# A change to a kernel

A Trainium2 kernel in raw Bass. Each change is traced through the code before it is run; then its result is given, and at the end why.

## The inputs

The reference program's inputs, by name, type and shape:

~~~text
x: float32 [4, 512, 128]
cond_1024: float32 [4, 128]
ctx_1024: float32 [4, 77, 128]
L0_xcond_attn1_wq: float32 [128, 1024]
L0_xcond_attn1_wk: float32 [128, 1024]
L0_xcond_attn1_wv: float32 [128, 1024]
L0_xcond_attn1_wo: float32 [1024, 128]
L0_xcond_attn1_bo: float32 [128]
L0_xcond_attn2_wq: float32 [128, 1024]
L0_xcond_attn2_wk: float32 [128, 1024]
L0_xcond_attn2_wv: float32 [128, 1024]
L0_xcond_attn2_wo: float32 [1024, 128]
L0_xcond_attn2_bo: float32 [128]
L0_xcond_ff_w1: float32 [128, 1024]
L0_xcond_ff_b1: float32 [1024]
L0_xcond_ff_w2: float32 [512, 128]
L0_xcond_ff_b2: float32 [128]
L0_xcond_norm1_w: float32 [128, 256]
L0_xcond_norm1_b: float32 [256]
L0_xcond_norm2_w: float32 [128, 256]
L0_xcond_norm2_b: float32 [256]
L0_xcond_norm3_w: float32 [128, 256]
L0_xcond_norm3_b: float32 [256]
L0_ffn_ln_g: float32 [128]
L0_ffn_ln_b: float32 [128]
L0_ffn_Wq: float32 [128, 1024]
L0_ffn_Wk: float32 [128, 1024]
L0_ffn_Wv: float32 [128, 1024]
L0_ffn_q_scale: float32 [16, 1, 64]
L0_ffn_k_scale: float32 [16, 1, 64]
L0_ffn_Wo: float32 [1024, 128]
L0_ffn_gate_w: float32 [128, 8]
L0_ffn_gate_b: float32 [8]
L0_ffn_w1: float32 [8, 128, 512]
L0_ffn_b1: float32 [8, 512]
L0_ffn_w2: float32 [8, 512, 128]
L0_ffn_b2: float32 [8, 128]
L1_xcond_W: float32 [128, 128]
L1_xcond_kernel: float32 [256, 384]
L1_xcond_recurrent_kernel: float32 [128, 384]
L1_xcond_bias: float32 [384]
L1_ffn_gate_w: float32 [8, 128]
L1_ffn_w1: float32 [8, 128, 512]
L1_ffn_w2: float32 [8, 512, 128]
~~~

## The kernel

This version passes the check below. Parts that the changes do not touch are left out, as marked.

~~~python
import math
from contextlib import ExitStack
import concourse.bass as bass
from concourse import mybir
F32 = mybir.dt.float32
BF16 = mybir.dt.bfloat16
U32 = mybir.dt.uint32
ALU = mybir.AluOpType
ACT = mybir.ActivationFunctionType
AX = mybir.AxisListType
P = 128
B = 4
S = 512
# ... lines 14 to 17 left out
HD = 64
E = 8
FC = 4
# ... lines 21 to 101 left out
def wait_positive(eng, sem, n):
    if not isinstance(n, int) or n > 0:
        eng.wait_ge(sem, n)
# ... lines 105 to 107 left out
def attention(nc, spent, name, h_cols, y, wqkv, wo, weights, ident, out_bias=None, masks=None, norm=None, q_scale=1.0, on_pool=None, then=None):
    causal = masks is not None
    U = 2 * NT
    def tile(n):
        return NT - 1 - n
# ... lines 113 to 118 left out
    with ExitStack() as ctx:
# ... lines 120 to 138 left out
        if norm is not None:
            ones_half, qk_gain, eps_l2 = norm
            sq, rnorm = sb("sq", [P, 2, S]), sb("rnorm", [P, 2, S])
            s_sq, s_ss, s_ln, s_rn = sem("sq"), sem("ss"), sem("ln"), sem("rn")
# ... lines 143 to 167 left out
        def _(pe):
# ... lines 169 to 179 left out
            def square_sums(it):
                wait_positive(pe, s_exp, it * U)
                for i in range(2):
                    wait_positive(pe, s_sq, it * 2 + i + 1)
                    for j in range(2):
                        half = slice(HD * j, HD * j + HD)
                        last = pe.matmul(sc[2 + i][half, :], ones_half[half, half], sq[half, i, :], start=True, stop=True,
# ... lines 187 to 277 left out
        def _(act):
            act.preload_act_table_set("natural_log_exp_and_others")
            def take_qk(it):
# ... lines 281 to 285 left out
                else:
                    for i, projected in enumerate((s_pq, s_pk)):
                        wait_positive(act, projected, it + 1)
                        act.activation(sq[:, i, :], sc[i][:], ACT.Square).then_inc(s_sq, 1)
# ... lines 290 to 429 left out
def first_causal(nc, spent, name, h_cols, y, wqkv, wo, weights, ident, masks, norm, q_scale, kc, vc):
# ... lines 431 to 435 left out
    with ExitStack() as ctx:
# ... lines 437 to 450 left out
        sq, rnorm = sb("sq", [P, 2, S]), sb("rnorm", [P, 2, S])
        s_pq, s_pv, s_sq, s_ss, s_ln, s_rn, s_qe, s_ke, s_ve = (
            sem(n) for n in ("pq", "pv", "sq", "ss", "ln", "rn", "qe", "ke", "ve"))
# ... lines 454 to 466 left out
        def _(pe):
# ... lines 468 to 477 left out
            def square_sums(it, i):
                pe.wait_ge(s_sq, it * 2 + i + 1)
                wait_positive(pe, s_ln, it * 2 + i)
                for j in range(2):
                    half = slice(HD * j, HD * j + HD)
                    last = pe.matmul(ss[half, :], ones_half[half, half], sq[half, i, :], start=True, stop=True,
                                     tile_position=(HD * j, HD * j))
                last.then_inc(s_ss, 1)
            def scores(it, j):
# ... lines 487 to 489 left out
                half = slice(HD * j, HD * j + HD)
                for b in range(B):
                    pe.matmul(sc[j][:, place(b)], q_sb[half, place(b)], kc[half, it, b, 0:P], start=b == 0, stop=False, skip_group_check=True)
# ... lines 493 to 501 left out
            def values(it):
# ... lines 503 to 505 left out
                for b in range(B):
                    for j in range(2):
                        half = slice(HD * j, HD * j + HD)
                        last = pe.matmul(ot[half, place(b)], vc[:, it, b, 0, half], probs_t[:, j, place(b)], start=True, stop=True,
# ... lines 510 to 544 left out
        def _(act):
            act.preload_act_table_set("natural_log_exp_and_others")
            def squares(it):
                for i in range(2):
                    act.wait_ge(s_pq, it * 2 + i + 1)
                    wait_positive(act, s_ss, (it - 1) * 2 + i + 1)
                    act.activation(sq[:, i, :], qk[i][:], ACT.Square).then_inc(s_sq, 1)
# ... lines 552 to 645 left out
def context_attention(nc, spent, name, h_cols, y, keys, outs, s_outs, ident, out_bias, then, ahead, x, x_bias):
# ... lines 647 to 650 left out
    with ExitStack() as ctx:
# ... lines 652 to 684 left out
        def _(pe):
            def scores(i):
                for half in range(2):
                    u = 2 * i + half
                    wait_positive(pe, s_shift, u - 1)
                    for k in range(2):
                        h = half * H // 2 + k * H // 4
# ... lines 692 to 830 left out
def feed_forward(nc, spent, h_cols, x, y, weights):
    with ExitStack() as ctx:
# ... lines 833 to 838 left out
        w1_sb, b1_sb, w2_sb, s_w = weights
        gate, hidden = sb("gate", [P, 2, S]), sb("hidden", [P, FC, S])
        up, gt, down = [pb("up0"), pb("up1")], [pb("gt0"), pb("gt1")], pb("down")
        s_up, s_gelu, s_hid, s_down, s_y, s_y0 = (sem(n) for n in ("up", "gelu", "hid", "down", "y", "y0"))
        block = ctx.enter_context(nc.Block())
        @block.tensor
        def _(pe):
            pe.sem_inc(s_down, 1)
            pe.wait_ge(s_w, 48)
            with pe.Fori(0, B) as b:
                for f in range(FC):
                    pe.wait_ge(s_hid, b * FC + max(f - 1, 0) + 1)
                    pe.matmul(up[f % 2][:], w1_sb[:, f * P:(f + 1) * P], h_cols[:, bass.ds(b * S, S)],
                              start=True, stop=True)
                    pe.matmul(gt[f % 2][:], w1_sb[:, (FC + f) * P:(FC + f + 1) * P], h_cols[:, bass.ds(b * S, S)],
                              start=True, stop=True).then_inc(s_up, 1)
                pe.wait_ge(s_y, b + 1)
                for f in range(FC):
                    pe.wait_ge(s_hid, b * FC + f + 2)
                    for j in range(NT):
                        last = pe.matmul(down[:, j * P:(j + 1) * P], hidden[:, f, j * P:(j + 1) * P], w2_sb[:, f, :],
                                         start=f == 0 and j == 0, stop=f == FC - 1, skip_group_check=True)
                last.then_inc(s_down, 1)
        @block.scalar
        def _(act):
            act.wait_ge(s_w, 48)
            with act.Fori(0, B) as b:
                for f in range(FC):
                    act.wait_ge(s_up, b * FC + f + 1)
                    if f >= 2:
                        act.wait_ge(s_hid, b * FC + f)
# ... lines 870 to 872 left out
        def _(dve):
            dve.sem_inc(s_hid, 1)
            dve.sem_inc(s_y, 1)
            dve.wait_ge(s_w, 48)
            with dve.Fori(0, B) as b:
                for f in range(FC):
                    dve.wait_ge(s_gelu, b * FC + f + 1)
                    if f == 0:
                        dve.wait_ge(s_down, b + 1)
                    dve.scalar_tensor_tensor(out=hidden[:, f, :], in0=up[f % 2][:], scalar=b1_sb[:, f:f + 1],
                                             in1=gate[:, f % 2, :], op0=ALU.add, op1=ALU.mult).then_inc(s_hid, 1)
# ... lines 884 to 886 left out
                dve.wait_ge(s_down, b + 2)
                dve.tensor_tensor(out, out, down[:].rearrange("p (t d) -> p t d", d=P), ALU.add).then_inc(s_y, 1)
def first_experts(nc, spent, name, h_cols, acc, gates, w1, w2, weights):
    w1_sb, w2_sb, b1_sb, s_w, s_b1 = weights
    RING = len(s_w)
    with ExitStack() as ctx:
# ... lines 893 to 897 left out
        up, down = [pb("up0"), pb("up1")], [pb("down0"), pb("down1")]
        s_up, s_gelu, s_down, s_acc = sem("up"), sem("gelu"), sem("down"), sem("acc")
# ... lines 900 to 902 left out
        def _(sp):
            for e in range(RING, E):
                sp.wait_ge(s_down, e - RING + 1)
                sp.dma_start(w1_sb[:, e % RING, :], w1[e]).then_inc(s_w[e % RING], 16)
                sp.dma_start(w2_sb[:, e % RING, :, :], w2[e]).then_inc(s_w[e % RING], 16)
        @block.tensor
        def _(pe):
            def first_product(e):
                pe.wait_ge(s_w[e % RING], 32 * (e // RING + 1))
                for f in range(FC):
                    n = e * FC + f
                    wait_positive(pe, s_gelu, n - 1)
                    pe.matmul(up[n % 2][:], w1_sb[:, e % RING, f * P:(f + 1) * P], tokens, start=True, stop=True).then_inc(s_up, 1)
            def second_product(e):
                wait_positive(pe, s_acc, e - 1)
                for f in range(FC):
                    pe.wait_ge(s_gelu, e * FC + f + 1)
                    for j in range(B):
                        last = pe.matmul(down[e % 2][:, j * P:(j + 1) * P], hidden[:, e % 2, f, j * P:(j + 1) * P], w2_sb[:, e % RING, f, :],
                                         start=f == 0 and j == 0, stop=f == FC - 1, skip_group_check=True)
                last.then_inc(s_down, 1)
# ... lines 924 to 929 left out
        def _(act):
            act.wait_ge(s_b1, 16)
            for n in range(E * FC):
                e, f = divmod(n, FC)
                act.wait_ge(s_up, n + 1)
                wait_positive(act, s_down, e - 1)
                act.activation(hidden[:, e % 2, f, :], up[n % 2][:], ACT.Gelu_apprx_tanh, bias=b1_sb[:, e, f:f + 1]).then_inc(s_gelu, 1)
        @block.vector
        def _(dve):
            for e in range(E):
                dve.wait_ge(s_down, e + 1)
                wait_positive(dve, s_acc, e)
                for j in range(B):
                    at = j * HEAD * E + e
                    last = dve.scalar_tensor_tensor(out=acc[:, j * NT, :], in0=down[e % 2][:, j * P:(j + 1) * P],
                                                    scalar=gates[:, at:at + 1], in1=acc[:, j * NT, :], op0=ALU.mult, op1=ALU.add)
                last.then_inc(s_acc, 1)
def best_experts(nc, name, h_cols, h_rows, x, gw, ident, numbers, known, scratch, w1, w2, out, s_out):
    UNITS, RING = E * B, 8
    with ExitStack() as ctx:
# ... lines 950 to 963 left out
        w1_sb, w2_sb = sb("w1_sb", [P, 2, FC * P]), sb("w2_sb", [P, 2, FC, P])
        fetched, tokens = sb("fetched", [P, RING, P]), sb("tokens", [P, 2, TOPK])
        hidden, result = sb("hidden", [P, 2, FC, TOPK]), sb("result", [TOPK, RING, P])
        turned, up, down, sums = ([pb(f"{n}{k}") for k in range(2)] for n in ("turned", "up", "down", "sums"))
        s_w, s_fetch = [sem(f"w{k}") for k in range(2)], [sem(f"fetch{k}") for k in range(RING)]
        s_added = [sem(f"added{k}") for k in range(B // 2)]
        (s_copy, s_fill, s_lg, s_step, s_exp, s_tiles, s_tp, s_best, s_places, s_float, s_lists, s_merge, s_slots, s_turn, s_tokens, s_up, s_gelu,
         s_down, s_result, s_numbers, s_spread, s_sums, s_summed) = (
            sem(n) for n in ("copy", "fill", "lg", "step", "exp", "tiles", "tp", "best", "places", "float", "lists", "merge", "slots", "turn", "tokens",
                             "up", "gelu", "down", "result", "numbers", "spread", "sums", "summed"))
# ... lines 974 to 980 left out
        def _(sp):
# ... lines 982 to 984 left out
            for e in range(E):
                wait_positive(sp, s_down, (e - 1) * B)
                sp.dma_start(w1_sb[:, e % 2, :], w1[e]).then_inc(s_w[e % 2], 16)
                sp.dma_start(w2_sb[:, e % 2, :, :], w2[e]).then_inc(s_w[e % 2], 16)
# ... lines 989 to 1018 left out
        def _(pe):
# ... lines 1020 to 1026 left out
            def first_product(i, e, b):
# ... lines 1028 to 1030 left out
                for f in range(FC):
                    last = pe.matmul(up[i % 2][:, f * P:(f + 1) * P], w1_sb[:, e % 2, f * P:(f + 1) * P], tokens[:, i % 2, :],
                                     start=True, stop=True)
                last.then_inc(s_up, 1)
            def second_product(i, e, b):
                pe.wait_ge(s_gelu, i + 1)
                wait_positive(pe, s_result, i - 1)
                for f in range(FC):
                    last = pe.matmul(down[i % 2][:, 0:P], hidden[:, i % 2, f, :], w2_sb[:, e % 2, f, :], start=f == 0, stop=f == FC - 1)
                last.then_inc(s_down, 1)
            pe.wait_ge(s_fill, 1)
            for b in range(B):
                last = pe.matmul(down[1][:, b * E:(b + 1) * E], h_cols[:, (b + 1) * S - P:(b + 1) * S], gw, start=True, stop=True)
            last.then_inc(s_lg, 1)
            pe.wait_ge(s_tiles, 1)
            pe.transpose(up[0][0:UNITS, 0:P], probs[:].rearrange("p b e -> p (b e)"), ident).then_inc(s_tp, 1)
# ... lines 1047 to 1050 left out
            pe.transpose(down[0][:, 0:UNITS], best[:], ident[0:UNITS, 0:UNITS]).then_inc(s_lists, 1)
            pe.wait_ge(s_float, 1)
            pe.transpose(down[1][:, 0:UNITS], places_f[:], ident[0:UNITS, 0:UNITS]).then_inc(s_lists, 1)
# ... lines 1054 to 1075 left out
        def _(act):
            act.wait_ge(s_step, 2)
            act.activation(expd[:], shifted[:], ACT.Exp).then_inc(s_exp, 1)
            for i, e, b in units:
                act.wait_ge(s_up, i + 1)
                wait_positive(act, s_down, i - 1)
                act.activation(hidden[:, i % 2, :, :], up[i % 2][:].rearrange("p (f k) -> p f k", k=P), ACT.Gelu).then_inc(s_gelu, 1)
        @block.vector
        def _(dve):
            def spread_of(x):
                return x[:].rearrange("p (t a) -> p t a", a=1).broadcast_to([P, B, E])
            def take_tokens(i, e, b):
                dve.wait_ge(s_turn, i + 1)
                wait_positive(dve, s_up, i - 1)
                dve.tensor_copy(tokens[:, i % 2, :], turned[i % 2][:, 0:P]).then_inc(s_tokens, 1)
            def take_result(i, e, b):
                dve.wait_ge(s_down, i + 1)
# ... lines 1093 to 1096 left out
                dve.tensor_scalar(result[:, i % RING, :], down[i % 2][:, 0:P], slot_gate[:, b * E + e:b * E + e + 1], None, ALU.mult)\
# ... lines 1098 to 1106 left out
            logits = down[1][:, 0:UNITS].rearrange("p (t e) -> p t e", e=E)
# ... lines 1108 to 1117 left out
            dve.tensor_copy(ranked[0][:], up[0][0:UNITS, 0:P]).then_inc(s_step, 1)
# ... lines 1119 to 1130 left out
            dve.tensor_tensor(worse[:], known_gate[:], down[0][:, 0:UNITS], ALU.is_lt).then_inc(s_merge, 1)
            dve.tensor_tensor(slot_gate[:], known_gate[:], down[0][:, 0:UNITS], ALU.max).then_inc(s_slots, 1)
            dve.wait_ge(s_lists, 2)
            dve.scalar_tensor_tensor(out=change[:], in0=down[1][:, 0:UNITS], scalar=float(S - P), in1=known_token[:],
# ... lines 1135 to 1156 left out
def gating(nc, name, h_cols, gates, gw, gb_rows, ident, acc, b2, per=NT):
    NTT = B * per
    with ExitStack() as ctx:
# ... lines 1160 to 1193 left out
        def _(dve):
# ... lines 1195 to 1220 left out
            for b in range(B):
                dve.tensor_copy(acc[:, b * NT:b * NT + per, :], tp[b][:, 0:per * P].rearrange("p (t d) -> p t d", d=P))
# ... lines 1223 to 1247 left out
def recurrence(nc, x_t, score_w, gate_w, h_w, x_w, h0_t, spare, x_products, later):
    with ExitStack() as ctx:
# ... lines 1250 to 1254 left out
            return ctx.enter_context(nc.semaphore(f"gru_{n}"))
        def tile(n, *shape):
            return ctx.enter_context(nc.sbuf_tensor(f"bg_{n}", [P, *shape], F32))
        def late_sem(n):
            return ctx.enter_context(nc.semaphore(f"bg_{n}"))
        h0, states = sb("h0", B), sb("states", 2 * 3 * B)
        p_t = sb("p_t", 3 * B)
        negmax, rtotal = sb("negmax", 1), sb("rtotal", 1)
        own = sb("own", 5 * 64)
        pre_r, th_r, c_in = sb("pre_r", 32), sb("th_r", 64), sb("c_in", 64)
        c_and_z, pre_z = own[:, 193:320:2], own[:, 257:320:2]
        x_in = spare[:, 0:2 * CHUNK * P].rearrange("p (k t g) -> p k t g", k=2, t=CHUNK)
        x_rows = spare[:, 2 * CHUNK * P:2 * CHUNK * P + 4 * P].rearrange("p (c g) -> p c g", c=4)
        th_z, th_z_t, cand, factors, terms = sb("th_z", 32), sb("th_z_t", 32), sb("cand", 32), sb("factors", 3 * B), sb("terms", 96)
        signs = sb("signs", 2 * B)
        fill = sb("fill", 2 * P, BF16)
        ps_sr, ps_tc, ps_ox = pb("ps_sr"), pb("ps_tc"), pb("ps_ox")
        ps_s, ps_r, ps_total = ps_sr[:, 0:CTX + 1], ps_sr[:, P:P + GATE_C], ps_sr[:, P + 32:P + 33]
        ps_t, ps_cz = ps_tc[:, 0:3 * B], ps_tc[:, P:P + 64]
        ps_own, ps_x = ps_ox[:, 0:P], ps_ox[:, P:4 * P]
        (s_init, s_load, s_table, s_score, s_turnedmm, s_ownmm, s_rmm, s_czmm, s_max, s_exp, s_rt, s_own, s_prer, s_thr, s_precz,
         s_thz, s_cin, s_cand, s_tz, s_onez, s_tc, s_h, s_olds, s_hist, s_xmm, s_xrow, s_xout) = (
            sem(n) for n in ("init", "load", "table", "score", "turnedmm", "ownmm", "rmm", "czmm", "max", "exp", "rt", "own",
                             "prer", "thr", "precz", "thz", "cin", "cand", "tz", "onez", "tc", "h", "olds", "hist", "xmm", "xrow", "xout"))
        s_xin = [sem(f"xin{i}") for i in range(2)]
        h_cols, x, y, g_rows, b_rows, gain, bias, ident = (later[n] for n in (
            "h_cols", "x", "y", "g_rows", "b_rows", "gain", "bias", "ident"))
        w1, b1, w2, wqkv, wo, kc, vc, masks, qk_gain, gw, gb_rows, b2 = (later[n] for n in (
            "w1", "b1", "w2", "wqkv", "wo", "kc", "vc", "masks", "qk_gain", "gate_w", "gate_b_rows", "b2"))
# ... lines 1284 to 1294 stand in the diff
        logits, shifted, expd, gate = (tile(n, B, E) for n in ("logits", "shifted", "expd", "gate"))
        LISTS, UNITS, ROUNDS = NT - 1, E * B, TOPK // 8
        choice_probs, choice_shifted = (sq[:, 0, LISTS * UNITS * i:LISTS * UNITS * (i + 1)].rearrange("p (t e) -> p t e", e=E) for i in range(2))
        choice_top, choice_sum, choice_rsum = (sq[:, 1, LISTS * B * i:LISTS * B * (i + 1)] for i in range(3))
        ranked = [u[0:UNITS, i, 0:LISTS * P] for i in range(2)]
        best, best_up, places_up = (hid[0:UNITS, 0, TOPK * i:TOPK * (i + 1)] for i in range(3))
        places = ctx.enter_context(nc.sbuf_tensor("bg_places", [UNITS, TOPK], U32))
        s_hturn, s_hadd, s_jcols, s_clogits, s_cstep, s_cexp, s_cturn, s_cbest, s_cplaces, s_crev, s_clists, s_ctaken = (
            late_sem(n) for n in ("hturn", "hadd", "jcols", "clogits", "cstep", "cexp", "cturn", "cbest", "cplaces", "crev", "clists", "ctaken"))
        known_gate, known_token = later["known"]
        top, gsum, rgsum = (tile(n, B) for n in ("top", "gsum", "rgsum"))
        gates_t = ctx.enter_context(nc.sbuf_tensor("bg_gates_t", [E, B * P], F32))
        s_stat, s_aggr, s_rstd, s_norm, s_gain, s_shift, s_x, s_turn, s_cols, s_xt = (
            late_sem(n) for n in ("stat", "aggr", "rstd", "norm", "gain", "shift", "x", "turn", "cols", "xt"))
        s_lg, s_gstep, s_gexp, s_gate, s_gt, s_gte, s_b2, s_y = (
            late_sem(n) for n in ("lg", "gstep", "gexp", "gate", "gt", "gte", "b2", "y"))
        wa_sb, wo_sb = tile("wa", 2, 3, P), tile("wo", 2, P)
        qk_sq, ss, rn, rows = tile("qk_sq", 4, HD), tile("ss", 4), tile("rn", 4), tile("rows", 2 * P)
        q_sb, k_own, v_own = tile("q", P), tile("k_own", P), tile("v_own", 4, P)
        probs, o_sb = tile("probs", 2, S), tile("o", P)
        amax, asum, arsum, q_gain10, inverse = tile("amax", 2), tile("asum", 2), tile("arsum", 2), tile("q_gain10", NP), tile("inverse", 1)
        s_wa, s_wo = ([late_sem(f"{n}{i}") for i in range(2)] for n in ("wa", "wo"))
        (s_pj, s_asq, s_ss, s_av, s_rn, s_rows, s_qkt, s_aq, s_asc, s_amax, s_aexp, s_art, s_apn, s_apt, s_apte, s_val, s_oe, s_awo, s_add) = (
            late_sem(n) for n in ("pj", "asq", "ss", "av", "rn", "rows", "qkt", "aq", "asc", "amax", "aexp", "art", "apn", "apt", "apte",
                                  "val", "oe", "awo", "add"))
        block = ctx.enter_context(nc.Block())
        n_init = 15
        history = x_t
        C, U = E * FC, NP * B
# ... lines 1324 to 1330 left out
        ATTENTION, GATING, EXPERTS = {1: 0}, {}, {}
        for g in (1, 2, 3):
            if g > 1:
                ATTENTION[g] = EXPERTS[g - 1] + C + (2 if PACE[g] == 2 else 1)
            GATING[g] = ATTENTION[g] + PACE[g] * (U - 1) + (9 if PACE[g] == 2 else 13)
            EXPERTS[g] = GATING[g] + 5
        ADDING = 8
        NORMS = [(g, n) for g in (1, 2, 3) for n in "ghi"]
        FIRST = {n: {"g": GATING[n[0]], "h": EXPERTS[n[0]] + C + 5, "i": EXPERTS[n[0]] + C + {1: 12, 2: 13, 3: 11}[n[0]]}[n[1]] for n in NORMS}
        tokens = h_cols.rearrange("p (b s) -> p b s", s=S)
        HISTORY = {g: FIRST[3, "i"] + 8 + 9 * g for g in range(LISTS)}
        for g in HISTORY:
            NORMS.append((g, "j"))
            FIRST[g, "j"] = HISTORY[g] + 2
        CHOICE = FIRST[LISTS - 1, "j"] + 6
        ROUND = CHOICE + 9
        REVERSE = ROUND + 3 * ROUNDS
        TURN = REVERSE + 9
        def state(t):
            at = t % 2 * 3 * B
            return states[:, at + 2:at + 3 * B:3]
        def own_tiles(of, g):
            return of[:].rearrange("p (b t) d -> p b t d", t=NT)[:, :, g, :]
        def source(norm):
            return own_tiles(x if norm[1] in "ij" else y, norm[0])
        def normed(norm):
            return own_tiles(y, norm[0]) if norm[1] == "j" else xn[:]
        def history_at(t, first):
            for g, at in HISTORY.items():
                if t == at + first:
                    yield g
        def round_at(t, step):
            r, rest = divmod(t - ROUND, 3)
            return [r] if rest == step and 0 <= r < ROUNDS else []
# ... lines 1365 to 1371 stand in the diff
                if 0 <= t - at - first < C:
                    yield g, t - at - first, (g - 1) * C + t - at - first
        def units_at(t, stage):
            for g, at in ATTENTION.items():
                n, rest = divmod(t - at - STAGES[PACE[g]][stage], PACE[g])
                if rest == 0 and 0 <= n < U:
                    yield g, n, (g - 1) * U + n
        BULK = {0: 0, **{g: FIRST[g, "i"] + 5 for g in (1, 2, 3)}}
        def bulk_at(t):
            for g, at in BULK.items():
                if 0 <= t - at < B:
                    yield g, t - at, g * B + t - at
        def from_rows(t):
            return t % P >= CHUNK
        def last_of_pair(m, stage):
# ... lines 1387 to 1393 stand in the diff
                    yield at, norm
        def gating_at(t, first):
            for at, g in enumerate(GATING):
                if t == GATING[g] + first:
                    yield at, g
        def experts_at(t, first):
            for g, at in EXPERTS.items():
                e, rest = divmod(t - at - first, FC)
                if rest == 0 and 0 <= e < E:
                    yield g, e, (g - 1) * E + e
        @block.sync
        def _(sp):
            def load_expert(m):
                wait_positive(sp, s_down, FC * (m - RING + 1))
                sp.dma_start(w1_sb[:, m % RING, :], w1[m % E]).then_inc(s_w[m % RING], 16)
                sp.dma_start(w2_sb[:, m % RING, :, :], w2[m % E]).then_inc(s_w[m % RING], 16)
            def load_projections(m):
                wait_positive(sp, s_pj, (m - 1) * B)
                sp.dma_start(wa_sb[:, m % 2, :, :], wqkv[m % NP]).then_inc(s_wa[m % 2], 16)
            def load_out(m):
                wait_positive(sp, s_awo, (m - 1) * B)
                sp.dma_start(wo_sb[:, m % 2, :], wo[m % NP]).then_inc(s_wo[m % 2], 16)
            def store_rows(g, b, n):
                sp.wait_ge(s_xrow, n + 1)
                sp.dma_start(x_products[g * P + CHUNK:(g + 1) * P, b, :], x_rows[0:P - CHUNK, :, :].rearrange("p c g -> p (c g)")).then_inc(s_xout, 16)
            def load_rows(k):
                sp.wait_ge(s_xout, 16 * B * (k * CHUNK // P + 1))
                sp.wait_ge(s_own, (k - 1) * CHUNK)
                for b in range(B):
# ... lines 1423 to 1425 left out
            sp.dma_start(b1_sb[:], b1.rearrange("e p n -> p e n")).then_inc(s_b1, 16)
# ... lines 1427 to 1445 left out
                        load_expert(m)
        @block.tensor
        def _(pe):
            def fill_in(n, bank):
                pe.matmul(bank[:, 2 * P:2 * P + n], fill[:, 0:P], fill[:, 0:n], start=True, stop=True)
            def gate_products(bank, lo, hi):
                for k in range(3):
                    for c in range(4):
                        last = pe.matmul(bank[32 * c:32 * c + B, 0:hi - lo], p_t[:, B * k:B * k + B],
                                         gate_w[:, k, GATE_ALL * c + lo:GATE_ALL * c + hi], start=k == 0, stop=k == 2,
                                         tile_position=(0, 32 * c))
                return last
            taken = turned = 0
            def up(g, n, m):
                e, f = m // FC, n % FC
                wait_positive(pe, s_bu, m)
                if n == 0:
                    pe.wait_ge(s_rows, g * U)
                    pe.wait_ge(s_av, g * U)
                    pe.wait_ge(s_cols, g)
                pe.wait_ge(s_w[e % RING], 32 * (e // RING + 1))
                pe.matmul(bk_in[:], w1_sb[:, e % RING, f * P:(f + 1) * P], tokens[:, :, g * P:(g + 1) * P], start=True, stop=True)\
                  .then_inc(s_up, 1)
            def down(g, n, m, of):
                e, f = m // FC, n % FC
                pe.wait_ge(s_hid, 2 * (m + 1))
                if f == 0:
                    wait_positive(pe, s_acc, (e - 1) * B)
                    pe.wait_ge(s_aexp, 2 * g * U)
# ... lines 1475 to 1484 stand in the diff
                wait_positive(pe, s_rows, m)
                wait_positive(pe, s_av, m)
                wait_positive(pe, s_bu, (g - 1) * C)
                pe.wait_ge(s_wa[at % 2], 16 * (at // 2 + 1))
                pe.matmul(bk_in[:, 0:3 * P], tokens[:, b, g * P:(g + 1) * P], wa_sb[:, at % 2, :, :].rearrange("p t n -> p (t n)"),
                          start=True, stop=True).then_inc(s_pj, 1)
            def turn_qk(g, n, m):
                pe.wait_ge(s_rows, m + 1)
                wait_positive(pe, s_aq, m)
                wait_positive(pe, s_add, max(m - 2, (g - 1) * U))
                wait_positive(pe, s_hid, 2 * (g - 1) * C)
                for i in range(2):
                    last = pe.transpose(qk_turned[:, i * P:(i + 1) * P], rows[:, i * P:(i + 1) * P], ident)
                last.then_inc(s_qkt, 1)
            def scores(g, n, m):
                pair, b = divmod(n, B)
                cached = min(g + 1, 3) * P
                pe.wait_ge(s_aq, m + 1)
                wait_positive(pe, s_aexp, 2 * m)
                wait_positive(pe, s_acc, (g - 1) * E * B)
                for j in range(2):
                    half = slice(HD * j, HD * j + HD)
                    pe.matmul(bk_pair[j][:, 0:cached], q_sb[half, :], kc[half, pair, b, 0:cached], start=True, stop=False, skip_group_check=True)
                if g == 3:
                    for j in range(2):
                        half = slice(HD * j, HD * j + HD)
                        pe.matmul(bk_pair[j][:, 3 * P:S], q_sb[half, :], k_own[half, :], start=False, stop=False, skip_group_check=True)
                for j in range(2):
                    pe.matmul(bk_pair[j][:, g * P:(g + 1) * P], masks[0], masks[1], start=False, stop=True, skip_group_check=True)\
                      .then_inc(s_asc, 1)
            def turn_probs(g, n, m, j):
# ... lines 1516 to 1519 left out
                for kt in range(g + 1):
                    last = pe.transpose(bk_turn[:, kt * P:(kt + 1) * P], probs[:, j, kt * P:(kt + 1) * P], ident)
                last.then_inc(s_apt, 1)
                taken += 1
            def values(g, n, m):
# ... lines 1525 to 1529 left out
                for kt in range(g + 1):
                    for j in range(2):
                        half = slice(HD * j, HD * j + HD)
                        v = v_own[:, m % 4, half] if kt == 3 else vc[:, pair, b, kt, half]
                        last = pe.matmul(bk_out[half, 0:P], v, turned_probs(g, m)[:, j, kt * P:(kt + 1) * P], start=kt == 0, stop=kt == g,
                                         tile_position=(0, HD * j))
                last.then_inc(s_val, 1)
            def project_out(g, n, m):
# ... lines 1538 to 1540 left out
                pe.matmul(bk_out[:, P:2 * P], o_sb[:], wo_sb[:, m // B % 2, :], start=True, stop=True).then_inc(s_awo, 1)
            def turn_rows(at, norm):
# ... lines 1543 to 1545 left out
                if norm[1] == "i":
                    pe.wait_ge(s_hid, 2 * norm[0] * C)
                    turned += 1
                if norm[1] == "j":
                    pe.wait_ge(s_xt, NT - 1)
                    pe.wait_ge(s_hid, 2 * (NT - 1) * C)
                    wait_positive(pe, s_jcols, norm[0])
                for j in range(B):
                    last = pe.transpose(bk_turn[:, j * P:(j + 1) * P], normed(norm)[:, j, :], ident)
                last.then_inc(s_turn, 1)
            def turn_history(g):
                pe.wait_ge(s_hist, (g + 1) * P)
                pe.wait_ge(s_bu, (NT - 1) * C)
# ... lines 1559 to 1562 left out
            def choice_logits():
                pe.wait_ge(s_jcols, LISTS)
                pe.wait_ge(s_acc, (NT - 1) * E * B)
                for i in range(LISTS * B):
                    g, b = divmod(i, B)
                    last = pe.matmul(bk_pair[1][:, i * E:(i + 1) * E], tokens[:, b, g * P:(g + 1) * P], later["gw2"], start=True, stop=True)
                last.then_inc(s_clogits, 1)
            def turn_choice():
                pe.wait_ge(s_cstep, 5)
                pe.wait_ge(s_acc, (NT - 1) * E * B)
                for g in range(LISTS):
                    last = pe.transpose(bk_pair[0][0:UNITS, g * P:(g + 1) * P],
                                        choice_probs[:, g * B:(g + 1) * B, :].rearrange("p b e -> p (b e)"), ident)
                last.then_inc(s_cturn, 1)
            def turn_lists():
                pe.wait_ge(s_crev, 16)
                pe.transpose(bk_pair[1][:, 0:UNITS], best_up, ident[0:UNITS, 0:UNITS])
                pe.transpose(bk_pair[1][:, UNITS:2 * UNITS], places_up, ident[0:UNITS, 0:UNITS]).then_inc(s_clists, 1)
            def gate_logits(at, g):
                pe.wait_ge(s_cols, g)
                pe.wait_ge(s_aexp, 2 * g * U)
                for j in range(B):
                    last = pe.matmul(bk_pair[1][:, j * E:(j + 1) * E], tokens[:, j, g * P:(g + 1) * P], gw, start=True, stop=True)
                last.then_inc(s_lg, 1)
            def turn_gates(at, g):
                pe.wait_ge(s_gate, at + 1)
                for j in range(B):
                    last = pe.transpose(bk_pair[1][0:E, j * P:(j + 1) * P], gate[:, j, :], ident)
                last.then_inc(s_gt, 1)
            def gate_biases(at, g):
                pe.wait_ge(s_gte, at + 1)
                for j in range(B):
                    last = pe.matmul(bk_pair[1][:, j * P:(j + 1) * P], gates_t[:, j * P:(j + 1) * P], b2, start=True, stop=True)
                last.then_inc(s_b2, 1)
            def x_rows_of(g, b, n):
                pe.wait_ge(s_own, BULK[g] + b + 1)
                wait_positive(pe, s_xt, g)
# ... lines 1600 to 1605 stand in the diff
                for g, n, m in units_at(t, "out"):
                    if PACE[g] == 3:
                        project_out(g, n, m)
                for g, n, m in units_at(t, "probs1"):
                    if PACE[g] == 2:
                        turn_probs(g, n, m, 1)
            def after_gates(t):
                busy = False
                for g, b, n in bulk_at(t):
                    x_rows_of(g, b, n)
                    busy = True
                for g, n, m in chunks_at(t, 0):
# ... lines 1618 to 1624 stand in the diff
                        turn_rows(at, norm)
                for g, n, m in units_at(t, "project"):
                    project(g, n, m)
                    busy = True
                for g, n, m in units_at(t, "probs0"):
                    turn_probs(g, n, m, 0)
                    busy = True
                for g, n, m in units_at(t, "probs1"):
                    if PACE[g] == 3:
                        turn_probs(g, n, m, 1)
                        busy = True
                for g, n, m in units_at(t, "scores"):
                    scores(g, n, m)
                    busy = True
                for g, n, m in units_at(t, "out"):
                    if PACE[g] == 2:
                        project_out(g, n, m)
                        busy = True
                for g, n, m in units_at(t, "values"):
                    values(g, n, m)
                    busy = True
                for g, n, m in units_at(t, "turn"):
                    if PACE[g] == 2:
                        turn_qk(g, n, m)
                        busy = True
                for at, g in gating_at(t, 5):
                    gate_logits(at, g)
                for at, g in gating_at(t, 8):
                    turn_gates(at, g)
# ... lines 1654 to 1697 left out
        def _(act):
            def unit_input(g, n, m):
                act.wait_ge(s_up, m + 1)
                wait_positive(act, s_hid, 2 * (m - 2))
                if n == 0:
                    act.wait_ge(s_val, g * U)
                act.activation(u[:, m % 3, :], bk_in[:], ACT.Identity, bias=b1_sb[:, n // FC, n % FC:n % FC + 1]).then_inc(s_bu, 1)
            def square(g, n, m):
                act.wait_ge(s_bu, m + 1)
                wait_positive(act, s_bth, m - 1)
                act.activation(sq[:, m % 2, :], u[:, m % 3, :], ACT.Square).then_inc(s_bsq, 1)
            def tangent(g, n, m):
                act.wait_ge(s_arg, m + 1)
                wait_positive(act, s_hid, 2 * (m - 1))
                if n < 2:
                    act.wait_ge(s_add, g * U)
                act.activation((bk_turn, bk_out)[m % 2][:], sq[:, m % 2, :], ACT.Tanh).then_inc(s_bth, 1)
# ... lines 1715 to 1718 left out
            def take_rows(at, norm):
                g, which = norm
                act.wait_ge(s_turn, 1 + sum(w != "h" for _, w in NORMS[:at]))
                if which == "g":
                    act.activation(tokens[:, :, g * P:(g + 1) * P], bk_turn[:].rearrange("p (b t) -> p b t", t=P), ACT.Identity,
                                   bias=bias, scale=gain).then_inc(s_cols, 1)
                elif which == "j":
                    act.activation(tokens[:, :, g * P:(g + 1) * P], bk_turn[:].rearrange("p (b t) -> p b t", t=P), ACT.Copy).then_inc(s_jcols, 1)
                else:
                    act.activation(x_t[:].rearrange("p (t b) -> p b t", b=B)[:, :, g * P:(g + 1) * P],
                                   bk_turn[:].rearrange("p (b t) -> p b t", t=P), ACT.Copy).then_inc(s_xt, 1)
# ... lines 1730 to 1735 left out
            def take_gates(at, g):
                act.wait_ge(s_gt, at + 1)
                act.activation(gates_t[:], bk_pair[1][0:E, :], ACT.Copy).then_inc(s_gte, 1)
            def take_biases(at, g):
                act.wait_ge(s_b2, at + 1)
                act.activation(own_tiles(y, g), bk_pair[1][:].rearrange("p (b d) -> p b d", d=P), ACT.Copy).then_inc(s_y, 1)
# ... lines 1742 to 1757 left out
            def exponentials(g, n, m, j):
                act.wait_ge(s_amax, 2 * m + j + 1)
                wait_positive(act, s_apt, 2 * (m - 1) + j + 1)
                act.activation(probs[:, j, 0:(g + 1) * P], bk_pair[j][:, 0:(g + 1) * P], ACT.Exp, bias=amax[:, j:j + 1],
                               accum_out=asum[:, j:j + 1]).then_inc(s_aexp, 1)
            def take_turned(g, n, m, j):
                act.wait_ge(s_apt, 2 * m + j + 1)
                wait_positive(act, s_val, m - 1)
                if n < 2:
                    wait_positive(act, s_down, (g - 1) * C)
                act.activation(turned_probs(g, m)[:, j, 0:(g + 1) * P], bk_turn[:, 0:(g + 1) * P], ACT.Copy).then_inc(s_apte, 1)
            def take_out(g, n, m):
                act.wait_ge(s_val, m + 1)
                wait_positive(act, s_awo, m)
                act.activation(o_sb[:], bk_out[:, 0:P], ACT.Copy).then_inc(s_oe, 1)
# ... lines 1773 to 1776 left out
            def after_exp(t):
                for g, n, m in chunks_at(t, 1):
# ... lines 1779 to 1800 left out
            def after_candidate(t):
                for g, b, n in bulk_at(t):
                    take_x_rows(g, b, n)
                for g, n, m in chunks_at(t, 2):
                    tangent(g, n, m)
                for g, n, m in chunks_at(t, 0):
# ... lines 1807 to 1831 left out
            act.wait_ge(s_b1, 16)
# ... lines 1833 to 1849 left out
        def _(pool):
            def argument(g, n, m):
                pool.wait_ge(s_bsq, m + 1)
                pool.tensor_scalar(sq[:, m % 2, :], sq[:, m % 2, :], GELU_CUBE, GELU_LINEAR, ALU.mult, ALU.add).then_inc(s_poly, 1)
                pool.wait_ge(s_poly, m + 1)
                pool.tensor_tensor(sq[:, m % 2, :], sq[:, m % 2, :], u[:, m % 3, :], ALU.mult).then_inc(s_arg, 1)
# ... lines 1856 to 1887 left out
            def after_history(t):
                for at, norm in norms_at(t, 4):
                    if norm[1] == "h":
                        gain_rows(at, norm)
                for at, norm in norms_at(t, 5):
                    if norm[1] == "h":
                        add_rows(at, norm)
                for at, g in gating_at(t, 5):
                    shift_rows(at, g)
                for g, n, m in chunks_at(t, 2):
                    argument(g, n, m)
                for g, n, m in units_at(t, "sums"):
                    qk_norms(g, n, m)
                for j in range(2):
                    for g, n, m in units_at(t, f"scale{j}"):
                        scale_probs(t, g, n, m, j)
                for at, norm in norms_at(t, 2):
                    norm_scales(at, norm)
            pool.wait_ge(s_init, n_init)
            for t in range(S):
                pool.wait_ge(s_h, t + 1)
                pool.tensor_tensor(terms[:, 0:3 * B].rearrange("p (b k) -> p b k", k=3)[:, :, 1:3],
                                   state(t).rearrange("p (b a) -> p b a", a=1).broadcast_to([P, B, 2]),
                                   signs[:].rearrange("p (b k) -> p b k", k=2), ALU.mult).then_inc(s_olds, 1)
                if t:
                    pool.tensor_copy(history[:, (t - 1) * B:t * B], state(t)).then_inc(s_hist, 1)
                after_history(t)
            pool.wait_ge(s_h, S + 1)
            pool.tensor_copy(history[:, (S - 1) * B:S * B], state(S)).then_inc(s_hist, 1)
        @block.vector
        def _(dve):
# ... lines 1919 to 1929 stand in the diff
                    dve.wait_ge(s_y, g)
                    dve.wait_ge(s_gstep, 6 * g)
                at = j * NT + g
                dve.scalar_tensor_tensor(out=y[:, at, :], in0=bk_pair[m % 2][:, j * P:(j + 1) * P],
                                         scalar=half_gates[:, at * E + e:at * E + e + 1], in1=y[:, at, :],
                                         op0=ALU.mult, op1=ALU.add).then_inc(s_acc, 1)
            def statistics(at, norm, j):
                g, which = norm
                if which == "g":
                    dve.wait_ge(s_add, g * U)
                elif which == "h":
                    dve.wait_ge(s_acc, g * E * B - B + j + 1)
                elif which == "i":
                    dve.wait_ge(s_x, g)
                else:
                    dve.wait_ge(s_hadd, g + 1)
                dve.bn_stats(stats[:, j, :], source(norm)[:, j, :]).then_inc(s_stat, 1)
            def moments(at, norm, j):
                dve.wait_ge(s_stat, B * at + j + 1)
                wait_positive(dve, s_rstd, 4 * at)
                dve.bn_aggr(mv[:, j, :], stats[:, j, :]).then_inc(s_aggr, 1)
            def spread_rows(of):
                return of[:].rearrange("p (t a) -> p t a", a=1).broadcast_to([P, B, E])
            def gate_bias(at, g):
                dve.wait_ge(s_lg, at + 1)
                dve.tensor_tensor(logits[:], bk_pair[1][:, 0:B * E].rearrange("p (t e) -> p t e", e=E),
                                  gb_rows.rearrange("p (a e) -> p a e", a=1).broadcast_to([P, B, E]), ALU.add).then_inc(s_gstep, 1)
            def gate_maximum(at, g):
                dve.wait_ge(s_gstep, 6 * at + 1)
# ... lines 1959 to 1985 left out
            def maximum(g, n, m, j):
                dve.wait_ge(s_asc, 2 * m + j + 1)
                wait_positive(dve, s_aexp, 2 * (m - 1) + j + 1)
                dve.tensor_reduce(amax[:, j:j + 1], bk_pair[j][:, 0:(g + 1) * P], axis=AX.X, op=ALU.max, negate=True).then_inc(s_amax, 1)
            def add_out(g, n, m):
# ... lines 1991 to 1993 left out
                if pair == 0:
                    dve.tensor_copy(y[:, at, :], bk_out[:, P:2 * P]).then_inc(s_add, 1)
                else:
                    dve.wait_ge(s_add, m - B + 1)
                    dve.tensor_tensor(y[:, at, :], y[:, at, :], bk_out[:, P:2 * P], ALU.add).then_inc(s_add, 1)
# ... lines 1999 to 2002 left out
            def spread_choice(of):
                return of.rearrange("p (t a) -> p t a", a=1).broadcast_to([P, LISTS * B, E])
            def choice_maximum():
                dve.wait_ge(s_clogits, 1)
                dve.tensor_reduce(choice_top, bk_pair[1][:, 0:LISTS * UNITS].rearrange("p (t e) -> p t e", e=E), axis=AX.X, op=ALU.max)\
                   .then_inc(s_cstep, 1)
            def choice_shift():
                dve.wait_ge(s_cstep, 1)
                dve.tensor_tensor(choice_shifted, bk_pair[1][:, 0:LISTS * UNITS].rearrange("p (t e) -> p t e", e=E),
# ... lines 2012 to 2021 left out
            def take_choice():
                dve.wait_ge(s_cturn, 1)
                dve.tensor_copy(ranked[0], bk_pair[0][0:UNITS, 0:LISTS * P]).then_inc(s_cstep, 1)
# ... lines 2025 to 2040 left out
            def take_lists():
                dve.wait_ge(s_clists, 1)
                dve.tensor_copy(known_gate[:], bk_pair[1][:, 0:UNITS]).then_inc(s_ctaken, 1)
                dve.tensor_copy(known_token[:], bk_pair[1][:, UNITS:2 * UNITS]).then_inc(s_ctaken, 1)
            def before_maximum(t):
# ... lines 2046 to 2053 left out
                for g, n, m in chunks_at(t, 3):
# ... lines 2055 to 2070 left out
            def after_maximum(t):
                for g, n, m in chunks_at(t, 3):
# ... lines 2073 to 2357 left out
def program(nc, a, out):
    with ExitStack() as ctx:
# ... lines 2360 to 2444 left out
        ff_sb = [ff.enter_context(nc.sbuf_tensor(f"ff_{n}_sb", k, F32)) for n, k in (("w1", [P, 2 * FC * P]), ("b1", [P, 2 * FC]), ("w2", [P, FC, P]))]
# ... lines 2446 to 2458 left out
        with ExitStack() as own:
            kc = own.enter_context(nc.sbuf_tensor("keys", [P, NP, B, 3 * P], F32))
            vc = own.enter_context(nc.sbuf_tensor("values", [P, NP, B, 3, P], F32))
# ... lines 2462 to 2470 left out
            moe_w1, moe_w2, moe_b1 = (moe.enter_context(nc.sbuf_tensor(f"moe_{n}", [P, *k], F32)) for n, k in (
                ("w1", (RING, FC * P)), ("w2", (RING, FC, P)), ("b1", (E, FC))))
# ... lines 2473 to 2480 left out
            gating(nc, "moe_gate", h_cols, gates[:], c["gate_w"], c["gate_b_rows"], ident, acc=y, b2=c["b2"], per=HEAD)
# ... lines 2482 to 2497 left out
            later = {"h_cols": h_cols[:], "x": x, "y": y, "g_rows": g_rows[:, 0:B, :],
                     "b_rows": b_rows[:, 0:B, :], "gain": c["ln_cols"][:, 0:1], "bias": c["ln_cols"][:, 1:2], "ident": ident,
                     "w1": a["moe_w1"], "b1": a["moe_b1"], "w2": a["moe_w2"], "wqkv": a["wqkv3"], "wo": a["wo3"], "kc": kc, "vc": vc,
# ... lines 2501 to 2575 left out
~~~

## The check

Each version is built for the chip and then run in the instruction-level simulator with its race detector on. The run must end, and the outputs must be finite and agree with the reference within bounds. A version can fail by a data race, a semaphore race, a deadlock, NaN or inf, wrong values, a read of memory that it has not written, or a refusal by the build. The simulator fills memory that was never written with NaN and refuses most reads of bytes that still belong to an earlier tile. The race detector takes semaphore waits and drains, with what follows from them, as order. Queue order serves between TensorE's matmuls and transposes, except in the row-tile case below; on another engine it does not order a compute instruction's write after an earlier compute instruction's read, whatever the distance. It also counts as data races, when nothing orders them, two engines on one PSUM bank and 32-partition quadrant, reads included; two matmuls from different row tiles of one tiling mode into one bank and quadrant; and two Pool instructions in which different Q7 cores both read or both write the same 16 partitions, the cores being counted from each operand's start partition. A wait on an engine's compute instruction covers its earlier compute instructions. Most reads of SBUF or PSUM bytes last written under another tensor's name are refused, padding included.

## Change 1, to the kernel above

~~~diff
--- before.py
+++ after.py
@@ -1284,11 +1284,11 @@
         bk_in, bk_pair, bk_turn, bk_out = pb("bg_in"), [pb("bg_pair0"), pb("bg_pair1")], pb("bg_turn"), pb("bg_out")
         RING = 3
         w1_sb, w2_sb, b1_sb = tile("w1", RING, FC * P), tile("w2", RING, FC, P), tile("b1", E, FC)
-        u, sq, hid = tile("u", 3, S), tile("sq", 2, S), tile("hid", 2, S)
+        u, sq, hid = tile("u", 3, S), tile("sq", 2, S), tile("hid", 3, S)
         half_gates = tile("half_gates", B * NT * E)
         s_w = [late_sem(f"w{i}") for i in range(RING)]
-        s_b1, s_up, s_bu, s_bsq, s_poly, s_arg, s_bth, s_hid, s_down, s_acc = (
-            late_sem(n) for n in ("b1", "up", "u", "sq", "poly", "arg", "th", "hid", "down", "acc"))
+        s_b1, s_up, s_bu, s_bsq, s_poly, s_arg, s_bth, s_hid, s_down, s_acc, s_most = (
+            late_sem(n) for n in ("b1", "up", "u", "sq", "poly", "arg", "th", "hid", "down", "acc", "most"))
         xn = tile("xn", B, P)
         stats, mv, var, rstd, nshift, power = (tile(n, *k) for n, k in (
             ("stats", (B, 6)), ("mv", (B, 2)), ("var", (B,)), ("rstd", (B,)), ("shift", (B,)), ("power", (B,))))
@@ -1365,7 +1365,7 @@
         def of_round(r):
             return slice(TOPK - 8 * (r + 1), TOPK - 8 * r)
         def turned_probs(g, m):
-            return u[:, 0:2, :] if m % 2 else hid[:]
+            return u[:, 0:2, :] if m % 2 else hid[:, 0:2, :]
         qk_turned = bk_out[:, 2 * P:4 * P]
         def chunks_at(t, first):
             for g, at in EXPERTS.items():
@@ -1387,7 +1387,7 @@
             g, n = divmod(m, NP)
             return ATTENTION[g + 1] + PACE[g + 1] * (n * B + B - 1) + STAGES[PACE[g + 1]][stage]
         def last_of_expert(m):
-            return EXPERTS[m // E + 1] + m % E * FC + FC - 1 + 4
+            return EXPERTS[m // E + 1] + m % E * FC + FC - 1 + 5
         def norms_at(t, first):
             for at, norm in enumerate(NORMS):
                 if t == FIRST[norm] + first:
@@ -1475,10 +1475,9 @@
                     if e % E:
                         pe.wait_ge(s_y, g)
                 for j in of:
-                    last = pe.matmul(bk_pair[e % 2][:, j * P:(j + 1) * P], hid[:, m % 2, j * P:(j + 1) * P], w2_sb[:, e % RING, f, :],
+                    last = pe.matmul(bk_pair[e % 2][:, j * P:(j + 1) * P], hid[:, m % 3, j * P:(j + 1) * P], w2_sb[:, e % RING, f, :],
                                      start=f == 0 and j == 0, stop=f == FC - 1, skip_group_check=True)
-                if B - 1 in of:
-                    last.then_inc(s_down, 1)
+                last.then_inc(s_down if B - 1 in of else s_most, 1)
             def project(g, n, m):
                 pair, b = divmod(n, B)
                 at = m // B
@@ -1600,6 +1599,8 @@
                 pe.matmul(ps_x[0:P - CHUNK, :], x_t[:].rearrange("p (t b) -> p b t", b=B)[:, b, g * P + CHUNK:(g + 1) * P], x_w.rearrange("p c g -> p (c g)"),
                           start=True, stop=True).then_inc(s_xmm, 1)
             def ahead_of_gates(t):
+                for g, n, m in chunks_at(t, 5):
+                    down(g, n, m, range(B - 1, B))
                 for g, n, m in units_at(t, "turn"):
                     if PACE[g] == 3:
                         turn_qk(g, n, m)
@@ -1618,7 +1619,7 @@
                     up(g, n, m)
                     busy = True
                 for g, n, m in chunks_at(t, 4):
-                    down(g, n, m, range(B))
+                    down(g, n, m, range(B - 1))
                     busy = True
                 for at, norm in norms_at(t, 4):
                     if norm[1] != "h":
@@ -1919,11 +1920,11 @@
             def hidden(g, n, m, i):
                 half = slice(i * 2 * P, (i + 1) * 2 * P)
                 dve.wait_ge(s_bth, m + 1)
-                wait_positive(dve, s_down, m - 1)
-                dve.scalar_tensor_tensor(out=hid[:, m % 2, half], in0=(bk_turn, bk_out)[m % 2][:, half], scalar=1.0, in1=u[:, m % 3, half],
+                wait_positive(dve, s_down, m - 2)
+                dve.scalar_tensor_tensor(out=hid[:, m % 3, half], in0=(bk_turn, bk_out)[m % 2][:, half], scalar=1.0, in1=u[:, m % 3, half],
                                          op0=ALU.add, op1=ALU.mult).then_inc(s_hid, 1)
             def add_expert(g, e, m, j):
-                dve.wait_ge(s_down, FC * (m + 1))
+                dve.wait_ge(s_down if j == B - 1 else s_most, FC * (m + 1))
                 if e:
                     dve.wait_ge(s_acc, (m - 1) * B + j + 1)
                 else:
~~~

### Trace

1. The diff, hunk by hunk.
 - `hid` grows from `tile("hid", 2, S)` to 3 slots (2 KiB more per partition), and a semaphore `s_most` is added.
 - `turned_probs` takes `hid[:, 0:2, :]`.
 - `last_of_expert` ends in + 5 rather than + 4.
 - In `down`, the stationary operand comes from `hid[:, m % 3, ...]`. The last matmul of a call increments `s_down` if `B - 1 in of`, else `s_most`.
 - `ahead_of_gates` gains `down(g, n, m, range(B - 1, B))` at chunk offset 5.
 - `after_gates` keeps `down(g, n, m, range(B - 1))` at offset 4.
 - `hidden` writes slot `m % 3` after `s_down >= m - 2`.
 - `add_expert` waits on `s_most` for j = 0, 1, 2 and on `s_down` for j = 3.

2. Slots of `hid`. Does the reuse wait cover the read? Chunk m = 3 writes slot 0, last used by chunk 0. The wait is `s_down >= 1`, and `s_down` = 1 comes from chunk 0's column 3, the last reader of that slot. Chunk 4 waits for 2 and reuses chunk 1's slot. For m = 95 the wait is 93, so chunk 92 is done, and 92 % 3 = 2 = 95 % 3. For m = 2, `wait_positive` skips, as the slot has no earlier chunk. The three-slot ring is exact.

3. Shape and other users of `hid`. `turned_probs(g, m)[:, j, ...]` needs [P, 2, S], and `hid[:, 0:2, :]` gives that, the same as `u[:, 0:2, :]`. Can chunk 32 (g = 2, n = 0), now in slot 2, and chunks 33 and 34 in slots 0 and 1 overwrite probabilities still being read? `tangent` for n < 2 waits `s_add >= g * U`, which follows every `values` of that group through `project_out`. Chunk 34's `hidden` runs on VectorE behind chunk 33's, whose `s_bth` wait stands on that tangent. In the other direction, `take_turned` for n < 2 waits `s_down >= (g - 1) * C`, which is now the column-3 increment and therefore covers every read of `hid`. The `best` lists use slot 0 after the last experts; their writers are in part left out.

4. Counts. Each chunk calls `down` twice: `range(3)` gives `s_most` + 1 and `range(3, 4)` gives `s_down` + 1. After chunk 3 of expert 0 both reach 4, which is FC * (0 + 1). After expert 23 both reach 96. Both semaphores are incremented only by TensorE, whose matmuls complete in program order, so no wait on them can be met by different increments.

5. Issue order of columns. For an expert starting at step T, chunk f's columns 0 to 2 go out at T + f + 4 in `after_gates`, and column 3 at T + f + 5 in `ahead_of_gates`. At T + 5, column 3 of f = 0 therefore precedes columns 0 to 2 of f = 1. The `start` flag belongs only to f = 0, j = 0, so the bits of the bank are cleared before all the rest. Column 3 of f = 0 finds clear bits and overwrites; f = 1 to 3 accumulate. At T + 8, column 3 of f = 3 goes to `bk_pair[e % 2]`, and the next expert's f = 0 goes to the other bank. The sums are right in value.

6. Waits inside the second call. For f = 0 the waits on `s_acc`, `s_aexp` and `s_y` are repeated with the same values and are already met. For f = 3 the only wait printed is `pe.wait_ge(s_hid, 2 * (m + 1))`, which the first call met as well. So column 3 of the last chunk carries no wait on any add.

7. Reader of the bank. For expert 0: `dve.wait_ge(s_down if j == B - 1 else s_most, FC * (m + 1))`, then `scalar_tensor_tensor(... in0=bk_pair[m % 2][:, j * P:(j + 1) * P] ...)`. With j = 0 the wait is `s_most >= 4`, met when columns 0 to 2 of f = 3 complete at T + 7. Column 3 of f = 3 is still to be written by TensorE, at T + 8, to the same 2 KiB bank and all four quadrants. The columns differ (0 to 127 against 384 to 511), but the Trainium skill's PSUM page states that a different address in the same bank and quadrant still collides, and that guarding must be by bank × quadrant.

8. Does another chain order the two? `ADDING = 8` fits the j = 0 add falling at T + 8, the very step of the column-3 matmul, though the call is left out. An add late in that step, behind a wait on the gate products, would follow column 3 by TensorE order. An add before the maximum could precede it if `ahead_of_gates` stands behind the exponential. An add between the maximum and the gate inputs would be ordered by neither. The positions of both calls are left out. Having `s_most` at all serves an add that need not follow column 3, since an add already behind it could have waited on `s_down` without cost.

9. Does the old code differ here? Formerly `s_down` covered all four columns of f = 3, so every add of that expert came after the last write to its bank. The next write to that bank, by expert e + 2 with f = 0, waits `s_acc >= (e + 1) * B`. The bank guard was therefore complete on printed lines. Now the interval between `s_most` and column 3 is open for j = 0, and possibly for j = 1 and 2.

10. Remaining places. `scores` waits on `s_acc` and `gate_logits` on `s_aexp`; the `s_acc` total still implies the j = 3 add, hence `s_down`. `load_expert` waits `s_down >= FC * (m - RING + 1)`, which covers column 3's read of `w2_sb`, and its step moves with `last_of_expert`. No cycle shows: column 3 needs only `s_hid`, and `hidden` for m + 1 needs only `s_down >= m - 1`. The operands stay legal: fp32, one PSUM input per VectorE instruction. The growth of 2 KiB cannot be set against an unknown total.

11. Weighing. The slot ring, counts, accumulation and reuse waits all hold. The open fault is the weaker guard: VectorE may read columns 0 to 2 of `bk_pair[e % 2]` after `s_most` while TensorE writes column 3 of the same bank, with no printed wait between them. Only an unseen chain through the recurrence could close it. The forecast is a PSUM bank race, first met at the first expert's j = 0 add.

Verdict before the run: it fails with a data race (chance of passing: 36 in 100).

### Result

The version failed with a data race.

~~~text
PsumBankConflict: PSUM bank conflict (core 0): PE WRITE(gru_bg_pair0) and the earlier DVE READ(gru_bg_pair0) both use PSUM bank 4, partitions 0-31, and nothing orders them: the earlier instruction is DVE instruction #2368 and engine PE is only synchronized with DVE instructions through #2367.
Prior Instruction I-56445 : DVE TensorScalarPtr wait:S[bg_gstep]>=6 out=[dt.float32@y_set+128:[[2048, 128], [1, 128]]] in=[dt.float32@gru_bg_pair0_set:[[512, 128], [1, 128]], dt.float32@bg_half_gates_set+8:[[128, 128], [1, 1]], dt.float32@y_set+128:[[2048, 128], [1, 128]]] op0=AluOpType.mult reverse0=False op1=AluOpType.add reverse1=False apply_transpose=False is_tensor_scalar_addr=False is_scalar_tensor_tensor=True is_tensor_tensor_scan=False negate_second_output=False  update:S[bg_acc]++1
Current Instruction I-16395 :  PE Matmult wait:S[bg_hid]>=8 out=[dt.float32@gru_bg_pair0_set+384:[[512, 128], [1, 128]]] in=[dt.float32@bg_w2_set+384:[[1536, 128], [1, 128]], dt.float32@bg_hid_set+384:[[1536, 128], [1, 128]]] start_tensor_calc=False stop_tensor_calc=True tile_size=(128, 128) tile_position=(0, 0)  update:S[bg_down]++1
~~~

## Trying a fix

Step 7 found this fault. DVE instruction #2368, waiting `bg_gstep` >= 6, is expert 0's j = 0 add; the PE write at `gru_bg_pair0_set+384`, waiting `bg_hid` >= 8, is chunk 3's column 3. The `s_most` guard must become `s_down` for every j.

~~~diff
--- before.py
+++ after.py
@@ -1925,5 +1925,5 @@
                                          op0=ALU.add, op1=ALU.mult).then_inc(s_hid, 1)
             def add_expert(g, e, m, j):
-                dve.wait_ge(s_down if j == B - 1 else s_most, FC * (m + 1))
+                dve.wait_ge(s_down, FC * (m + 1))
                 if e:
                     dve.wait_ge(s_acc, (m - 1) * B + j + 1)
~~~

Every add now follows column 3 of its expert's last chunk, the bank's last write, while the split and the three slots stay. The new risk is a cycle between that matmul and the j = 0 add. The message shows PE synchronized only through #2367, so the matmul does not need add #2368, and expert 0 has no cycle. `s_most` is merely counted. A hidden fault in left-out users of `hid` remains possible, but a pass is likely. Chance of passing: 87 in 100.

The patched version passed the check.

The run confirms that the order from `s_down` clears the race without a deadlock; the patched version was not run on a chip. It cures the fault and keeps the deferred column 3 and the third slot, but gives up the early adds and leaves `s_most` without a waiter. "must become `s_down` for every j" is too strong: column 3 at f = 3 could instead wait on `s_acc` for the adds let go early, with the other adds behind `s_down`. The left-out call positions decide for which adds such a wait closes no cycle.

## Why change 1 failed

The check and the Trainium skill's PSUM page give the rule: two engines on one bank and quadrant collide, even at disjoint columns. Before the change, `s_down` counted all four columns, so each add followed its expert's last write to the bank. Real overlap on a chip gives an error and mostly wrong reads, so the fault is harm there; the failing version was not run on one.

The trace in hindsight. Step 7, with 6, decided it, and step 9 rightly names the old guard.

Step 10 is false twice. "column 3 needs only `s_hid`": for f = 0 the second call repeats the `s_acc` and `s_aexp` waits too, and the `s_y` wait where `e % E` is not 0. "`hidden` for m + 1 needs only `s_down >= m - 1`": it also waits `s_bth >= m + 2`. Neither touches the finding.

Step 8 rests on left-out call positions. The message settles its doubt for the j = 0 add of expert 0: no chain orders it against column 3. It does not name j = 1 or 2; the patched version puts them behind `s_down` as well, so the run does not show whether they raced.

To carry over. When one completion semaphore of a PSUM bank is split so that a reader may start before the bank's last matmul, check that each later matmul on the same quadrants of that bank is ordered against that reader, by a wait or by a chain of waits, since disjoint columns of one bank and quadrant still collide.
